# A change to a kernel

A Trainium2 kernel in raw Bass. Each change is traced through the code before it is run; then its result is given, and at the end why.

## The inputs

From the reference program:

~~~python
kernel_name = 'mk_perceiver_d1_seqx_r2_420c5b'
~~~

The reference program's inputs, by name, type and shape:

~~~text
x: float32 [8, 64, 512]
ctx_1024: float32 [8, 1601, 512]
L0_xattn_Wq: float32 [512, 512]
L0_xattn_Wk: float32 [512, 512]
L0_xattn_Wv: float32 [512, 512]
L0_xattn_gru_wih: float32 [1536, 512]
L0_xattn_gru_whh: float32 [1536, 512]
L0_xattn_gru_bih: float32 [1536]
L0_xattn_gru_bhh: float32 [1536]
L0_xattn_slot_norm_w: float32 [512]
L0_xattn_input_norm_w: float32 [512]
L0_attn_Wqkv: float32 [1536, 512]
L0_attn_bqkv: float32 [1536]
L0_attn_Wo: float32 [512, 512]
L0_attn_bo: float32 [512]
L0_ffn_router_w: float32 [512, 8]
L0_ffn_router_b: float32 [8]
L0_ffn_routed_w1: float32 [8, 512, 256]
L0_ffn_routed_w3: float32 [8, 512, 256]
L0_ffn_routed_w2: float32 [8, 256, 512]
L0_ffn_shared_w1: float32 [2, 512, 256]
L0_ffn_shared_w3: float32 [2, 512, 256]
L0_ffn_shared_w2: float32 [2, 256, 512]
~~~

## The kernel

This version passes the check below. Parts that the changes do not touch are left out, as marked.

~~~python
from contextlib import ExitStack
import concourse.bass as bass
from concourse import mybir
F32 = mybir.dt.float32
F16 = mybir.dt.float16
BF16 = mybir.dt.bfloat16
I32 = mybir.dt.int32
ALU = mybir.AluOpType
ACT = mybir.ActivationFunctionType
AX = mybir.AxisListType.X
P = 128
B, K, D, M = 8, 64, 512, 1601
DC = D // P
# ... lines 14 to 17 left out
ITERS = 3
# ... lines 19 to 21 left out
ROWS = B * K
RT = ROWS // P
WS = 128.0
# ... lines 25 to 29 left out
HD = D // HC
HG = HC // 4
NJ = 3 * HG
GB = 8
HEAD_SCALE = float(HD) ** -0.5
NE, NS = 8, 2
# ... lines 36 to 41 stand in the diff
    def __call__(self, ins):
        self.n += 1
        ins.then_inc(self.sem, 1)
        return self.n
    def after(self, n):
        self.eng.wait_ge(self.sem, self.base + n)
def rsqrt(dve, st, v, y, t):
    st.after(st(dve.tensor_scalar(y.bitcast(I32), v.bitcast(I32), -0.5, MAGIC, ALU.mult, ALU.add)))
    for _ in range(3):
# ... lines 51 to 53 left out
def root_seed(dve, st, v, y, ready):
    dve.tensor_scalar(y.bitcast(I32), v.bitcast(I32), -0.5, MAGIC, ALU.mult, ALU.add).then_inc(ready, 1)
# ... lines 56 to 74 left out
def normalise(dve, st, src, dst, mv, small, ready):
    var, rstd, tmp = (small[:, j] for j in range(3))
    st.after(st(dve.tensor_scalar(var, mv[:, :, 1], LN_EPS, None, ALU.add)))
    rsqrt(dve, st, var, rstd, tmp)
    for t in range(RT):
        dve.tensor_scalar(dst[:, t], src[:, t], mv[:, t, 0:1], rstd[:, t:t + 1], ALU.subtract,
                          ALU.mult).then_inc(ready, 1)
def split_passes(lhs, rhs):
    return [(lhs(0), rhs(0)), (lhs(0), rhs(1)), (lhs(1), rhs(0))]
def words(buf):
    return buf[:].rearrange("p c m -> p (c m)").bitcast(F32)
# ... lines 86 to 95 left out
def recurrence(nc, c, dram, slots, rows, big, e):
    cleared = []
    with ExitStack() as ctx:
        def sb(name, shape, dt=F32):
            return ctx.enter_context(nc.sbuf_tensor(name, shape, dt))
        def sem(name):
            cleared.append(nc.alloc_semaphore(name=name))
            return cleared[-1]
# ... lines 104 to 118 left out
        ctxT = big.ctxT
# ... lines 120 to 174 left out
        consts_done, picks, zeroed = sem("consts_done"), sem("picks"), sem("zeroed")
# ... lines 176 to 178 left out
        folded, folded_f32, folded_hi, folded_lo = (sem(n) for n in ("folded", "folded_f32", "folded_hi", "folded_lo"))
# ... lines 180 to 198 left out
        updated, u_split, gated = sems("updated"), sems("u_split"), sems("gated")
        rz_tanh, cand_sum, cand_tanh, h_new = sems("rz_tanh"), sems("cand_sum"), sems("cand_tanh"), sems("h_new")
        dve_done, pool_done = sem("s_dve_done"), sem("s_pool_done")
        NF = DC + DC * 3
        ROUNDS = ITERS * PAIRS + 1
# ... lines 204 to 225 left out
        block = ctx.enter_context(nc.Block())
        @block.sync
        def _(sp):
# ... lines 229 to 268 left out
            for g, (first, end, highs, lows) in enumerate(((0, 16, 9, 7), (16, 2 * GC, GC, GC))):
# ... lines 270 to 274 left out
                sp.dma_start_transpose(whhT[:, first:end].rearrange("p a c m -> p (a c) m"),
                                       whh_halves[:, first:end].rearrange("p s d -> p (s d)")).then_inc(whh_turned[g], 16)
            sp.wait_ge(folded, NF)
# ... lines 278 to 291 left out
            sp.dma_start(rows, dram.x.rearrange("b k d -> (b k) d").rearrange("(t p) d -> p t d", p=P)).then_inc(big.x_in, 16)
            for n in range(2):
                sp.wait_ge(stored[n], 16 * (PAIRS - 1))
            sp.dma_start(slots[:, 0:RT - 1].rearrange("p t c r -> p (t c r)"),
                         res_d[:, 0:RT - 1].rearrange("p t c n k -> p (t c n k)")).then_inc(big.res_in, 16)
            sp.wait_ge(scored[0], PAIRS * ITERS)
# ... lines 298 to 305 stand in the diff
                pool.dma_start(vec_rows[at:at + DC, :], src.rearrange("(c p) -> c p", p=P)).then_inc(vec_in, 16)
            pool.memset(c.ident32[:], 0.0).then_inc(consts_done, 1)
            pool.memset(c.ones32[:], 1.0).then_inc(consts_done, 1)
            pool.memset(bias_rows, 0.0).then_inc(zeroed, 1)
            pool.wait_ge(consts_done, 2)
            pool.affine_select(out=c.ident32[:], in_=c.ident32[:], compare_op=ALU.not_equal, fill=1.0,
                               base=0, pattern=[[-1, P]], channel_multiplier=1).then_inc(consts_done, 1)
            pool.memset(tail[:], 0.0).then_inc(zeroed, 1)
            pool.wait_ge(zeroed, 2)
            bih, bhh = (b.rearrange("(c p) -> c p", p=P) for b in (dram.gru_bih, dram.gru_bhh))
            for half in range(2):
                at = 32 * half
                for dst, src in ((0, bih[0:2 * DC]), (2 * DC, bhh[0:2 * DC]), (4 * DC, bhh[2 * DC:GC]), (5 * DC, bih[2 * DC:GC])):
                    pool.dma_start(bias_rows[at + dst:at + dst + src.shape[0], :], src).then_inc(bias_in, 16)
# ... lines 320 to 322 left out
            for part, (first, others) in enumerate(((0, (2 * DC, 32, 32 + 2 * DC)), (4 * DC, (32 + 4 * DC,)))):
                pool.tensor_copy(c.pick[:, part], one_of(first)).then_inc(picks, 1)
# ... lines 325 to 352 left out
        def _(act):
# ... lines 354 to 365 left out
            def turned_block(t):
                act.wait_ge(turned, t + 1)
                act.activation(wihT[:, 0, :, t * P:(t + 1) * P], turn_bank(t).rearrange("p (c g) -> p c g", c=DC), ACT.Copy,
                               scale=WS).then_inc(turned_hi, 1)
            def x_out(t):
# ... lines 371 to 729 left out
        def _(pe):
            def turn(t):
                if t % DC == 0:
                    pe.wait_ge(wih_in[t // DC], 16)
                if t >= 4:
                    pe.wait_ge(turned_lo, t - 3)
                for dc in range(DC):
                    mm = pe.transpose(turn_bank(t)[:, dc * P:(dc + 1) * P], wih_raw[:, t, dc * P:(dc + 1) * P], c.ident32[:])
                mm.then_inc(turned, 1)
# ... lines 739 to 782 left out
            def hidden(n, a, b):
                chunks([gate_cols(n, g) for g in range(a, b)],
                       lambda i, dc, o: whhT[:, (whh_lo_at if i else whh_hi_at)(a + o), dc], hs[n], False)
# ... lines 786 to 828 left out
            def one_round(r):
                both = r + 1 < ROUNDS
# ... lines 831 to 888 left out
    nc.clear_and_free_semaphores(cleared)
    nc.all_engine_barrier()
def wqkv_rows(big):
    return words(big.ctxT[0])[:, 0:NJ * D].rearrange("p (j d) -> p j d", j=NJ)
def load_wqkv(sp, dram, big):
    w_rows = dram.Wqkv.rearrange("(i ii s e) d -> ii s e i d", i=HG, ii=4, s=3)
# ... lines 895 to 901 stand in the diff
        def sem(name):
            return ctx.enter_context(nc.semaphore("p_" + name))
        bank = ctx.enter_context(nc.psum_tensor("p_bank", [P, 8, 512], F32))
        xn = slots.rearrange("p t c r -> p t (c r)")
        xT = sb("p_xT", [P, 2, DC, ROWS], F16)
        raw = wqkv_rows(big)
        wo_raw = sb("p_wo_raw", [P, DC, D])
        bias_rows = sb("p_bias_rows", [NJ, P])
        bias = sb("p_bias", [P, NJ])
# ... lines 911 to 916 stand in the diff
                "turned_hi", "turned_lo", "b_turned", "b_out", "projected", "proj_out", "moved", "dve_done"))
        def turned_dst(j, part):
            if j < NJ:
                return wT[:, part, :, j * P:(j + 1) * P]
            return woT[:, part, :, (j - NJ) * P:(j - NJ + 1) * P]
        b_rows = dram.bqkv.rearrange("(i ii s e) -> s i ii e", i=HG, ii=4, s=3)
        AHEAD = DC
        block = ctx.enter_context(nc.Block())
# ... lines 925 to 935 stand in the diff
                act.dma_start(bias_rows[HG * s:HG * s + HG, :].rearrange("i (ii e) -> i ii e", ii=4),
                              b_rows[s]).then_inc(b_in, 16)
            def turned_high(j):
                act.wait_ge(turned, j + 1)
                act.activation(turned_dst(j, 0), bank[:, 4 + j % 4, :].rearrange("p (c g) -> p c g", c=DC),
                               ACT.Copy, scale=WS).then_inc(turned_hi, 1)
            for j in range(AHEAD):
                turned_high(j)
            for t in range(RT):
                act.wait_ge(x_turned, t + 1)
                act.copy(xT[:, 0, :, t * P:(t + 1) * P], bank[:, t, :].rearrange("p (c r) -> p c r", c=DC)).then_inc(x_hi, 1)
            act.wait_ge(b_out, 1)
            for j in range(NJ):
                turned_high(j + AHEAD)
                act.wait_ge(projected, j + 1)
                act.activation(raw[:, j, :], bank[:, j % 4, :], ACT.Identity, bias=bias[:, j:j + 1],
                               scale=1.0 / WS).then_inc(proj_out, 1)
        @block.vector
        def _(dve):
            st = Steps(dve, dve_done)
            dve.wait_ge(big.x_in, 16)
# ... lines 957 to 961 left out
            def turned_low(j):
                dve.wait_ge(turned_hi, j + 1)
                dve.scalar_tensor_tensor(turned_dst(j, 1), bank[:, 4 + j % 4, :].rearrange("p (c g) -> p c g", c=DC),
                                         WS, turned_dst(j, 0), ALU.mult, ALU.subtract).then_inc(turned_lo, 1)
# ... lines 966 to 976 left out
        def _(pe):
# ... lines 978 to 983 left out
            def turn(j):
                if j >= 4:
                    pe.wait_ge(turned_lo, j - 3)
                if j == NJ:
                    pe.wait_ge(wo_in, 16)
                src = raw[:, j] if j < NJ else wo_raw[:, j - NJ]
                for dc in range(DC):
                    mm = pe.transpose(bank[:, 4 + j % 4, dc * P:(dc + 1) * P], src[:, dc * P:(dc + 1) * P], c.ident32[:])
                mm.then_inc(turned, 1)
# ... lines 993 to 1014 left out
def head_attention(nc, c, dram, slots, rows, folded, woT, big, ex):
    qT, kT, vT = folded
    with ExitStack() as ctx:
        def sb(name, shape, dt=F32):
            return ctx.enter_context(nc.sbuf_tensor(name, shape, dt))
        def sem(name):
            return ctx.enter_context(nc.semaphore("t_" + name))
# ... lines 1022 to 1024 left out
        yb = ctx.enter_context(nc.psum_tensor("t_y", [P, 512], F32))
# ... lines 1026 to 1044 left out
        block = ctx.enter_context(nc.Block())
        @block.sync
        def _(sp):
            for ii in range(4):
                sp.dma_start(vT[:, ii:HC:4, :], wqkv_rows(big)[32 * ii:32 * ii + 32, 2 * HG:3 * HG, :]).then_inc(v_moved, 16)
            sp.dma_start(bo_row[:], dram.bo.partition_broadcast(P)).then_inc(bo_in, 16)
            for t in range(RT):
                sp.wait_ge(vals_out, 4 * (t + 1))
                for ii in range(4):
                    sp.dma_start(valsT[32 * ii:32 * ii + 32, :, t * P:(t + 1) * P],
                                 vals[:, ii:HC:4, t * P:(t + 1) * P]).then_inc(moved[t], 16)
        @block.gpsimd
        def _(pool):
            pool.memset(prob, 0.0).then_inc(zeroed, 1)
# ... lines 1059 to 1169 left out
        def _(pe):
# ... lines 1171 to 1195 left out
            def values(k):
# ... lines 1197 to 1205 left out
            def project(t):
                pe.wait_ge(vals_lo, t + 1)
                if t >= 1:
                    pe.wait_ge(y_out, t)
# ... lines 1210 to 1214 left out
                mm.then_inc(y_done, 1)
            scores(0)
            scores(1)
            for k in range(B):
# ... lines 1219 to 1221 left out
                    scores(k + 2)
                if k >= 4 and k % 2 == 0:
                    project((k - 4) // 2)
# ... lines 1225 to 1237 stand in the diff
            return ctx.enter_context(nc.sbuf_tensor(name, shape, dt))
# ... lines 1239 to 1422 stand in the diff
                    mm = pe.transpose(yb[:, t, dc * P:(dc + 1) * P], xn[:, t, dc * P:(dc + 1) * P], c.ident32[:])
                mm.then_inc(x_turned, 1)
            pe.wait_ge(x_out, RT)
# ... lines 1426 to 1490 stand in the diff
                     Wqkv, bqkv, Wo, bo, router_w, router_b, routed_w1, routed_w3, routed_w2,
                     shared_w1, shared_w3, shared_w2, out):
    dram = Named()
    dram.x, dram.ctx, dram.Wq, dram.Wk, dram.Wv = x, ctx_1024, Wq, Wk, Wv
    dram.gru_wih, dram.gru_whh, dram.gru_bih, dram.gru_bhh = gru_wih, gru_whh, gru_bih, gru_bhh
    dram.slot_norm_w, dram.input_norm_w = slot_norm_w, input_norm_w
    dram.Wqkv, dram.bqkv, dram.Wo, dram.bo = Wqkv, bqkv, Wo, bo
    dram.router_w, dram.router_b = router_w, router_b
    dram.routed, dram.shared = (routed_w1, routed_w3, routed_w2), (shared_w1, shared_w3, shared_w2)
    with ExitStack() as ctx:
        def sb(name, shape, dt):
            return ctx.enter_context(nc.sbuf_tensor(name, shape, dt))
        def sem(name):
            return ctx.enter_context(nc.semaphore(name))
        c = Named()
        c.ident32, c.ones32 = sb("ident32", [P, P], F32), sb("ones32", [P, P], F32)
        c.bias16 = sb("bias16", [P, P], F16)
        c.pick = sb("pick", [P, 2, 2 * DC], F16)
        big = Named()
        big.ctxT = [sb(f"ctxT{n}", [P, HALVES * DC, P], F16) for n in range(2)]
        big.last = sb("unit2", [P, HALVES, D], F16)
        in_last = big.last[:].rearrange("p s d -> p (s d)").bitcast(F32)
        rows = in_last[:, 0:RT * D].rearrange("p (t d) -> p t d", t=RT)
        slots = in_last[:, RT * D:2 * RT * D].rearrange("p (t c r) -> p t c r", t=RT, c=DC)
        big.wqkv_in = sem("wqkv_in")
# ... lines 1516 to 1526 stand in the diff
            wqkvT = folded[2][:].rearrange("p c t -> p (c t)").bitcast(F16)[:, 0:2 * DC * G3]\
# ... lines 1528 to 1534 stand in the diff
        'L0_xattn_gru_bih', 'L0_xattn_gru_bhh', 'L0_xattn_slot_norm_w', 'L0_xattn_input_norm_w', 'L0_attn_Wqkv',
        'L0_attn_bqkv', 'L0_attn_Wo', 'L0_attn_bo', 'L0_ffn_router_w', 'L0_ffn_router_b', 'L0_ffn_routed_w1',
        'L0_ffn_routed_w3', 'L0_ffn_routed_w2', 'L0_ffn_shared_w1', 'L0_ffn_shared_w3', 'L0_ffn_shared_w2']
_OUTS = [((8, 64, 512), 'float32')]
def kernel(**inputs):
# ... lines 1540 to 1545 left out
    for name in _INS:
        a = _np.ascontiguousarray(inputs[name])
        arrays[f"in_{name}_dram"] = a
        args.append(nc.dram_tensor(f"in_{name}_dram", a.shape, _mybir.dt.from_np(a.dtype), kind="ExternalInput").ap())
    for i, (shape, dtype) in enumerate(_OUTS):
        dt = _mybir.dt.from_np(_np.dtype(dtype))
        args.append(nc.dram_tensor(f"out_{i}_dram", shape, dt, kind="ExternalOutput").ap())
    perceiver_kernel(nc, *args)
    r = _run(nc, [arrays], core_ids=[0])
    got = tuple(r.results[0][f"out_{i}_dram"] for i in range(len(_OUTS)))
    return got[0]
~~~

## The check

Each version is built for the chip and then run in the instruction-level simulator with its race detector on. The run must end, and the outputs must be finite and agree with the reference within bounds. A version can fail by a data race, a semaphore race, a deadlock, NaN or inf, wrong values, a read of memory that it has not written, or a refusal by the build. The simulator fills memory that was never written with NaN and refuses most reads of bytes that still belong to an earlier tile. The race detector takes semaphore waits and drains, with what follows from them, as order. Queue order serves between TensorE's matmuls and transposes, except in the row-tile case below; on another engine it does not order a compute instruction's write after an earlier compute instruction's read, whatever the distance. It also counts as data races, when nothing orders them, two engines on one PSUM bank and 32-partition quadrant, reads included; two matmuls from different row tiles of one tiling mode into one bank and quadrant; and two Pool instructions in which different Q7 cores both read or both write the same 16 partitions, the cores being counted from each operand's start partition. A wait on an engine's compute instruction covers its earlier compute instructions. Most reads of SBUF or PSUM bytes last written under another tensor's name are refused, padding included.

## Change 1, to the kernel above

~~~diff
--- before.py
+++ after.py
@@ -36,6 +36,8 @@
 HH = 2
 GS = 4.0
 MAGIC = 1597463007.0
+CHUNKS = DC + HH
+NB = (2 * ROWS) // P + NE - 1
 class Steps:
     def __init__(self, eng, sem):
         self.eng, self.sem, self.base, self.n = eng, sem, 0, 0
@@ -298,8 +300,7 @@
             load_wqkv(sp, dram, big)
             sp.wait_ge(scored[1], PAIRS * ITERS)
             for n in range(NS):
-                load_w13(sp, dram.shared, n, e, n)
-                load_w2(sp, dram.shared, n, e, n)
+                load_expert(sp, dram.shared, n, e.raw[n], e.shared_in[n])
         @block.gpsimd
         def _(pool):
             for at, src in ((0, dram.slot_norm_w), (DC, dram.input_norm_w)):
@@ -895,7 +896,7 @@
     for s in range(3):
         for ii in range(4):
             sp.dma_start(wqkv_rows(big)[32 * ii:32 * ii + 32, HG * s:HG * s + HG, :], w_rows[ii, s]).then_inc(big.wqkv_in, 16)
-def project_qkv(nc, c, dram, slots, rows, folded, wT, woT, big):
+def project_qkv(nc, c, dram, slots, rows, folded, wT, woT, big, e):
     with ExitStack() as ctx:
         def sb(name, shape, dt=F32):
             return ctx.enter_context(nc.sbuf_tensor(name, shape, dt))
@@ -911,6 +912,8 @@
         stats = sb("p_stats", [P, RT, 6])
         mv = sb("p_mv", [P, RT, 2])
         small = sb("p_small", [P, 3, RT])
+        nothing = sb("p_nothing", [P, 2 * D], F16)
+        cleared = sem("cleared")
         wo_in, b_in, h_rows, x_rows, xn_ready, x_turned, x_hi, x_lo, turned, turned_hi, turned_lo, \
             b_turned, b_out, projected, proj_out, moved, dve_done = (sem(n) for n in (
                 "wo_in", "b_in", "h_rows", "x_rows", "xn_ready", "x_turned", "x_hi", "x_lo", "turned",
@@ -925,11 +928,16 @@
         @block.sync
         def _(sp):
             sp.dma_start(wo_raw[:], dram.Wo.rearrange("(c p) d -> p c d", p=P)).then_inc(wo_in, 16)
+            sp.wait_ge(cleared, 1)
+            sp.dma_start(e.xg_d.rearrange("(b p) d -> p b d", p=P), nothing[:].unsqueeze(1).to_broadcast([P, NB, 2 * D])).then_inc(e.zeroed, 16)
             for s in range(2):
                 sp.wait_ge(proj_out, HG * (s + 1))
                 for ii in range(4):
                     sp.dma_start(folded[s][:, ii:HC:4, :], raw[32 * ii:32 * ii + 32, HG * s:HG * s + HG, :]).then_inc(moved, 16)
             sp.wait_ge(moved, 8 * 16)
+        @block.gpsimd
+        def _(pool):
+            pool.memset(nothing[:], 0.0).then_inc(cleared, 1)
         @block.scalar
         def _(act):
             for s in range(3):
@@ -1225,13 +1233,12 @@
                 values(k)
             project(RT - 2)
             project(RT - 1)
-def load_w13(eng, weights, ex, e, slot):
+def load_expert(eng, weights, ex, dst, landed):
     for j in range(2):
-        src = weights[j][bass.ds(ex, 1)].rearrange("a (c p) n -> (a p) c n", p=P)
-        eng.dma_start(e.raw[:, slot, j].rearrange("p (c n) -> p c n", c=src.shape[1]), src).then_inc(e.w13_in[slot], 16)
-def load_w2(eng, weights, ex, e, slot):
-    src = weights[2][bass.ds(ex, 1)].rearrange("a (c p) n -> (a p) c n", p=P)
-    eng.dma_start(e.raw[:, slot, 2].rearrange("p (c n) -> p c n", c=src.shape[1]), src).then_inc(e.w2_in[slot], 16)
+        eng.dma_start(dst[:, 0:DC * D].rearrange("p (c n) -> p c n", c=DC)[:, :, j * HH * P:(j + 1) * HH * P],
+                      weights[j][ex].rearrange("(c p) n -> p c n", p=P)).then_inc(landed, 16)
+    eng.dma_start(dst[:, DC * D:CHUNKS * D].rearrange("p (c n) -> p c n", c=HH),
+                  weights[2][ex].rearrange("(c p) n -> p c n", p=P)).then_inc(landed, 16)
 def experts(nc, c, dram, rows, out, e):
     with ExitStack() as ctx:
         def sb(name, shape, dt=F32):
@@ -1239,184 +1246,311 @@
         def sem(name):
             return ctx.enter_context(nc.semaphore("e_" + name))
         yb = ctx.enter_context(nc.psum_tensor("e_y", [P, RT, D], F32))
-        hid = ctx.enter_context(nc.psum_tensor("e_hid", [P, 2, HH, ROWS], F32))
-        xn = sb("e_xn", [P, RT, D])
-        xT = sb("e_xT", [P, DC, ROWS])
-        xs = sb("e_xs", [P, 2, DC, ROWS], F16)
+        hid = ctx.enter_context(nc.psum_tensor("e_hid", [P, 2, D], F32))
+        gTb = ctx.enter_context(nc.psum_tensor("e_gTb", [P, D], F32))
+        route = ctx.enter_context(nc.psum_tensor("e_route", [P, D], F32))
+        wall = sb("e_wall", [P, 2 * CHUNKS * NE + 3, D], F16)
+        ws = sb("e_ws", [P, NS, 2, CHUNKS, D], F16)
+        in_0, in_1, in_2 = e.free
+        xn, xT = (in_0[:, j * RT * D:(j + 1) * RT * D] for j in range(2))
+        xn, xT = xn.rearrange("p (t d) -> p t d", t=RT), xT.rearrange("p (c r) -> p c r", c=DC)
+        x16 = in_0[:, 2 * RT * D:3 * RT * D].bitcast(F16).rearrange("p (t i d) -> p t i d", t=RT, i=2)
+        shared_raw = e.raw
+        got = in_1[:, 0:2 * RT * D].rearrange("p (j t d) -> p j t d", j=2, t=RT)
+        ysb = in_1[:, 2 * RT * D:3 * RT * D].rearrange("p (b d) -> p b d", b=RT)
+        xs = in_2[:, 0:RT * D].bitcast(F16).rearrange("p (i c r) -> p i c r", i=2, c=DC)
+        xg = in_2[:, RT * D:2 * RT * D].bitcast(F16).rearrange("p (b c r) -> p b c r", b=4, c=2 * DC)
+        g32 = in_2[:, 2 * RT * D:2 * RT * D + 2 * HH * P].rearrange("p (b h) -> p b h", b=2)
+        th = in_0[:, 3 * RT * D:].rearrange("p (b h) -> p b h", b=2)
+        gs = in_1[:, 3 * RT * D:].bitcast(F16).rearrange("p (b i h r) -> p b i h r", b=2, i=2, h=HH)
         small = sb("e_small", [P, 3, RT])
         rw = sb("e_rw", [P, DC, NE])
         rb_row = sb("e_rb_row", [P, NE])
         rank = sb("e_rank", [P, NE])
-        lg = sb("e_lg", [P, RT, NE])
-        key = sb("e_key", [P, RT, NE])
-        pick1 = sb("e_pick1", [P, RT, NE])
-        pick2 = sb("e_pick2", [P, RT, NE])
-        rest = sb("e_rest", [P, RT, NE])
+        lg, key, rest, place, both = (sb("e_" + n, [P, RT, NE]) for n in ("lg", "key", "rest", "place", "both"))
+        pick = [sb(f"e_pick{j}", [P, RT, NE]) for j in range(2)]
         col = sb("e_col", [P, 4, RT])
-        gT = sb("e_gT", [NE, 2, ROWS], F16)
-        sel = sb("e_sel", [NE, NE, P], F16)
-        gate_row = sb("e_gate_row", [P, NE, ROWS])
-        raw = e.raw
-        ws = sb("e_ws", [P, 2, 2, 3, 1024], F16)
-        th = sb("e_th", [P, HH * ROWS])
-        gs = sb("e_gs", [P, 2, 2, HH, ROWS], F16)
-        x_ready, x_turned, x_out, x_hi, x_lo, r_in, routed, gexp_in, gexp_out, gates_out, g_turned, gT_hi, gT_lo, \
-            spread, spread_out, w13_hi, w13_lo, w2_hi, w2_lo, hid_done, tanhd, hid_read, g_f32, g_hi, g_lo, y_done, y_last, y_out, o_out, \
-            consts, dve_done = (sem(n) for n in (
-                "x_ready", "x_turned", "x_out", "x_hi", "x_lo", "r_in", "routed", "gexp_in", "gexp_out",
-                "gates_out", "g_turned", "gT_hi", "gT_lo", "spread", "spread_out", "w13_hi", "w13_lo", "w2_hi", "w2_lo", "hid_done", "tanhd",
-                "hid_read", "g_f32", "g_hi", "g_lo", "y_done", "y_last", "y_out", "o_out", "consts", "dve_done"))
-        def experts_in_turn(eng, base, body):
-            for n in range(NS):
-                body(n, 0, n % 2, n, False)
-            with eng.Fori(0, NE // 2 - 1) as i:
-                base(i)
-                for u in range(2):
-                    body(NS + 2 * i + u, i + 1, u, 2 * i + u, True)
-            base(NE // 2 - 1)
-            for u in range(2):
-                body(NS + NE - 2 + u, NE // 2, u, NE - 2 + u, True)
-        def left(n, ahead):
-            return not isinstance(n, int) or n + ahead < NS + NE
+        gates = sb("e_gates", [P, 2, RT])
+        earlier = sb("e_earlier", [P, P])
+        count = sb("e_count", [P, NE])
+        sums = [sb(f"e_sums{j}", [P, 2 * NE]) for j in range(2)]
+        where = sb("e_where", [P, 2, RT])
+        where_i = sb("e_where_i", [P, 2, RT], I32)
+        block_no = sb("e_block_no", [P, NB])
+        past = sb("e_past", [P, NB, NE])
+        owner = sb("e_owner", [P, NB])
+        owner_i = sb("e_owner_i", [P, NB], I32)
+        y_d = nc.dram_tensor("y_scratch", [NB * P, D], F32)
+        x_ready, x_turned, x_out, x_hi, x_lo, r_in, x16_hi, x16_lo, routed, consts, picked, counted, gexp_in, gexp_out, gates_out, \
+            placed, owned, scattered, ws_hi, ws_lo, wall_hi, wall_lo, hid_done, tanhd, g_done, g_turned, gs_hi, gs_lo, \
+            down_done, shared_out, y_copied, summed, o_out, dve_done = (sem(n) for n in (
+                "x_ready", "x_turned", "x_out", "x_hi", "x_lo", "r_in", "x16_hi", "x16_lo", "routed", "consts", "picked", "counted",
+                "gexp_in", "gexp_out", "gates_out", "placed", "owned", "scattered", "ws_hi", "ws_lo", "wall_hi", "wall_lo",
+                "hid_done", "tanhd", "g_done", "g_turned", "gs_hi", "gs_lo", "down_done", "shared_out", "y_copied", "summed", "o_out",
+                "dve_done"))
+        wall_in = [sem(f"wall_in{n}") for n in range(NE)]
+        xg_in = [sem(f"xg_in{s}") for s in range(4)]
+        y_stored = [sem(f"y_stored{s}") for s in range(RT)]
+        got_in = [sem(f"got_in{t}") for t in range(RT)]
+        NSB = NS * RT
+        NALL = NSB + NB
+        NW = NE * CHUNKS
+        def wall_raw(n):
+            return wall[:, 2 * n + 3:2 * n + 5].rearrange("p s d -> p (s d)").bitcast(F32)
+        def wall_half(reg, i, chunk):
+            span = wall[:, 3 * i:3 * i + 2 * NW].rearrange("p (n s) d -> p n s d", s=2 * CHUNKS)
+            return span[:, bass.ds(reg, 1), 2 * chunk].rearrange("p a d -> p (a d)")
+        def chunks_in(b):
+            return (min(CHUNKS * b, NW), min(CHUNKS * (b + 1), NW))
         block = ctx.enter_context(nc.Block())
         @block.sync
         def _(sp):
             sp.dma_start(rw[:], dram.router_w.rearrange("(c p) n -> p c n", p=P)).then_inc(r_in, 16)
             sp.dma_start(rb_row[:], dram.router_b.partition_broadcast(P)).then_inc(r_in, 16)
-            with sp.Fori(0, NE // 2) as i:
-                for u in range(2):
-                    n = NS + 2 * i + u
-                    sp.wait_ge(w13_lo, n - 1)
-                    load_w13(sp, dram.routed, 2 * i + u, e, u)
-                    sp.wait_ge(w2_lo, n - 1)
-                    load_w2(sp, dram.routed, 2 * i + u, e, u)
+            for n in range(NE):
+                load_expert(sp, dram.routed, n, wall[:, 2 * CHUNKS * n + 3:2 * CHUNKS * (n + 1) + 3].rearrange("p s d -> p (s d)").bitcast(F32),
+                            wall_in[n])
+            sp.wait_ge(scattered, 2 * RT * 16)
+            for k in range(NB):
+                if k >= 4:
+                    sp.wait_ge(hid_done, NSB + k - 3)
+                sp.dma_start_transpose(xg[:, k % 4], e.xg_d[k * P:(k + 1) * P, :]).then_inc(xg_in[k % 4], 16)
             for t in range(RT):
-                sp.wait_ge(y_out, t + 1)
+                sp.wait_ge(summed, t + 1)
                 sp.dma_start(out.rearrange("b k d -> (b k) d")[t * P:(t + 1) * P, :], rows[:, t]).then_inc(o_out, 16)
             sp.wait_ge(o_out, 16 * RT)
         @block.gpsimd
         def _(pool):
             for n in range(NE):
                 pool.memset(rank[:, n:n + 1], float(NE - n)).then_inc(consts, 1)
+            for k in range(NB):
+                pool.memset(block_no[:, k:k + 1], float(k)).then_inc(consts, 1)
+            for j in range(2):
+                pool.memset(sums[j][:], 0.0).then_inc(consts, 1)
+            pool.affine_select(out=earlier[:], in_=c.ones32[:], compare_op=ALU.is_gt, fill=0.0,
+                               base=0, pattern=[[1, P]], channel_multiplier=-1).then_inc(consts, 1)
+            pool.wait_ge(e.zeroed, 16)
+            pool.wait_ge(x16_hi, 1)
+            pool.wait_ge(x16_lo, 1)
+            pool.wait_ge(placed, 1)
+            for t in range(RT):
+                for j in range(2):
+                    pool.indirect_dma_start(e.xg_d[:, :], bass.IndirectOffsetOnAxis(where_i[:, j, t:t + 1], axis=0),
+                                            x16[:, t].rearrange("p i d -> p (i d)"), None).then_inc(scattered, 16)
+            for s in range(RT):
+                pool.wait_ge(y_stored[s], 16 * len(range(s, NB, RT)))
+            pool.wait_ge(ws_lo, NS)
+            pool.wait_ge(ws_hi, NS)
+            for t in range(RT):
+                for j in range(2):
+                    pool.indirect_dma_start(got[:, j, t], None, y_d[:, :],
+                                            bass.IndirectOffsetOnAxis(where_i[:, j, t:t + 1], axis=0)).then_inc(got_in[t], 16)
         @block.scalar
         def _(act):
-            def high_w13(n, turn, slot):
-                act.wait_ge(e.w13_in[slot], (turn + 1) * 32)
-                if not isinstance(n, int) or n >= 2:
-                    act.wait_ge(hid_done, n - 1)
-                act.activation(ws[:, slot, 0, 0:2], raw[:, slot, 0:2], ACT.Copy, scale=WS).then_inc(w13_hi, 1)
-            def high_w2(n, turn, slot):
-                act.wait_ge(e.w2_in[slot], (turn + 1) * 16)
-                if not isinstance(n, int) or n >= 2:
-                    act.wait_ge(y_done, n - 1)
-                act.activation(ws[:, slot, 0, 2], raw[:, slot, 2], ACT.Copy, scale=WS).then_inc(w2_hi, 1)
-            high_w13(0, 0, 0)
-            high_w2(0, 0, 0)
+            def shared_high(s):
+                act.wait_ge(e.shared_in[s], 48)
+                act.activation(ws[:, s, 0].rearrange("p c d -> p (c d)"), shared_raw[s], ACT.Copy, scale=WS).then_inc(ws_hi, 1)
+            def wall_high(first, end):
+                for n in range(first, end):
+                    if n % CHUNKS == 0:
+                        act.wait_ge(wall_in[n // CHUNKS], 48)
+                    if n >= 2:
+                        act.wait_ge(wall_lo, n - 1)
+                    act.activation(wall[:, 2 * n], wall_raw(n), ACT.Copy, scale=WS).then_inc(wall_hi, 1)
+            def tanh_of(b):
+                act.wait_ge(hid_done, b + 1)
+                if b >= 2:
+                    act.wait_ge(g_done, b - 1)
+                act.activation(th[:, b % 2], hid[:, b % 2, 0:HH * P], ACT.Tanh, scale=0.5 / WS).then_inc(tanhd, 1)
+            def turned_high(b):
+                act.wait_ge(g_turned, b + 1)
+                if b >= 2:
+                    act.wait_ge(down_done, b - 1)
+                act.copy(gs[:, b % 2, 0], gTb[:, 0:HH * P].rearrange("p (h r) -> p h r", h=HH)).then_inc(gs_hi, 1)
+            def y_out(k):
+                act.wait_ge(down_done, NSB + k + 1)
+                if k == 0:
+                    act.wait_ge(ws_lo, NS)
+                if k >= RT:
+                    act.wait_ge(y_stored[k % RT], 16 * (k // RT))
+                act.activation(ysb[:, k % RT], yb[:, k % RT], ACT.Copy, scale=1.0 / (WS * GS)).then_inc(y_copied, 1)
+                act.wait_ge(y_copied, k + 1)
+                act.dma_start(y_d[k * P:(k + 1) * P, :], ysb[:, k % RT]).then_inc(y_stored[k % RT], 16)
+            shared_high(0)
             for t in range(RT):
                 act.wait_ge(x_turned, t + 1)
                 act.copy(xT[:, :, t * P:(t + 1) * P], yb[:, t, :].rearrange("p (c r) -> p c r", c=DC)).then_inc(x_out, 1)
             act.wait_ge(x_out, RT)
-            act.copy(xs[:, 0], xT[:]).then_inc(x_hi, 1)
-            high_w13(1, 0, 1)
-            act.wait_ge(gexp_in, 1)
-            act.activation(lg[:], lg[:], ACT.Exp).then_inc(gexp_out, 1)
-            def gates_spread(n):
-                act.wait_ge(spread, n + 1)
-                act.activation(gate_row[:, n], yb[:, (n + 2) % RT, :], ACT.Copy,
-                               scale=0.5 / (WS * WS)).then_inc(spread_out, 1)
-            def expert(n, turn, slot, ex, is_routed):
-                act.wait_ge(hid_done, n + 1)
-                if not isinstance(n, int) or n >= 1:
-                    act.wait_ge(g_lo, n)
-                act.activation(th[:], hid[:, 0].rearrange("p c t -> p (c t)"), ACT.Tanh, scale=0.5 / WS).then_inc(tanhd, 1)
-                if isinstance(n, int) and n == 0:
-                    act.wait_ge(g_turned, 1)
-                    act.activation(gT[:, 0], yb[0:NE, 1, :], ACT.Copy, scale=GS).then_inc(gT_hi, 1)
-                    for m in range(NE):
-                        gates_spread(m)
-                act.wait_ge(g_f32, n + 1)
-                act.copy(gs[:, slot, 0], th[:].rearrange("p (c t) -> p c t", c=HH)).then_inc(g_hi, 1)
-                if left(n, 1):
-                    high_w2(n + 1, turn + slot, 1 - slot)
-                if left(n, 2):
-                    high_w13(n + 2, turn + 1, slot)
-            experts_in_turn(act, lambda i: None, expert)
+            act.copy(xs[:, 0], xT).then_inc(x_hi, 1)
+            act.wait_ge(x_ready, RT)
+            act.copy(x16[:, :, 0], xn).then_inc(x16_hi, 1)
+            for b in range(NALL + 2):
+                if b == 1:
+                    shared_high(1)
+                if b == 2:
+                    act.wait_ge(gexp_in, 1)
+                    act.activation(col[:, 2], col[:, 2], ACT.Exp).then_inc(gexp_out, 1)
+                if b < NALL:
+                    tanh_of(b)
+                if 1 <= b <= NALL:
+                    turned_high(b - 1)
+                if b >= NSB + 2:
+                    y_out(b - NSB - 2)
+                wall_high(*chunks_in(b))
         @block.vector
         def _(dve):
             st = Steps(dve, dve_done)
-            normalise(dve, st, rows, xn, e.mv, small, x_ready)
-            def low_w13(n, slot):
-                dve.wait_ge(w13_hi, n + 1)
-                dve.scalar_tensor_tensor(ws[:, slot, 1, 0:2], raw[:, slot, 0:2], WS, ws[:, slot, 0, 0:2], ALU.mult,
-                                         ALU.subtract).then_inc(w13_lo, 1)
-            def low_w2(n, slot):
-                dve.wait_ge(w2_hi, n + 1)
-                dve.scalar_tensor_tensor(ws[:, slot, 1, 2], raw[:, slot, 2], WS, ws[:, slot, 0, 2], ALU.mult,
-                                         ALU.subtract).then_inc(w2_lo, 1)
-            low_w13(0, 0)
-            dve.wait_ge(x_hi, 1)
-            dve.tensor_tensor(xs[:, 1], xT[:], xs[:, 0], ALU.subtract).then_inc(x_lo, 1)
-            st(dve.tensor_copy(sel[:], c.ident32[0:NE, 0:NE].unsqueeze(2).to_broadcast([NE, NE, P])))
-            dve.wait_ge(r_in, 32)
-            dve.wait_ge(routed, 1)
-            dve.wait_ge(consts, NE)
+            def shared_low(s):
+                dve.wait_ge(ws_hi, s + 1)
+                dve.scalar_tensor_tensor(ws[:, s, 1].rearrange("p c d -> p (c d)"), shared_raw[s], WS, ws[:, s, 0].rearrange("p c d -> p (c d)"),
+                                         ALU.mult, ALU.subtract).then_inc(ws_lo, 1)
+            def wall_low(first, end):
+                for n in range(first, end):
+                    dve.wait_ge(wall_hi, n + 1)
+                    dve.scalar_tensor_tensor(wall[:, 2 * n + 3], wall_raw(n), WS, wall[:, 2 * n], ALU.mult, ALU.subtract).then_inc(wall_lo, 1)
+            def gated(b):
+                dve.wait_ge(tanhd, b + 1)
+                t = th[:, b % 2]
+                st.after(st(dve.scalar_tensor_tensor(t, t, 1.0, hid[:, b % 2, 0:HH * P], ALU.add, ALU.mult)))
+                if b >= 2:
+                    dve.wait_ge(g_turned, b - 1)
+                dve.scalar_tensor_tensor(g32[:, b % 2], t, 0.5 * GS / (WS * WS), hid[:, b % 2, HH * P:2 * HH * P], ALU.mult, ALU.mult)\
+                    .then_inc(g_done, 1)
+            def turned_low(b):
+                dve.wait_ge(gs_hi, b + 1)
+                dve.tensor_tensor(gs[:, b % 2, 1], gTb[:, 0:HH * P].rearrange("p (h r) -> p h r", h=HH), gs[:, b % 2, 0], ALU.subtract)\
+                    .then_inc(gs_lo, 1)
+            def shared_sum(t):
+                dve.wait_ge(down_done, RT * (NS - 1) + t + 1)
+                dve.scalar_tensor_tensor(rows[:, t], yb[:, t], 1.0 / (WS * GS), rows[:, t], ALU.mult, ALU.add).then_inc(shared_out, 1)
             def wide(a):
                 return a.unsqueeze(2).to_broadcast([P, RT, NE])
             ranks = rank[:].unsqueeze(1).to_broadcast([P, RT, NE])
-            st.after(st(dve.tensor_tensor(lg[:], yb[:, 0, 0:RT * NE].rearrange("p (t n) -> p t n", n=NE),
-                                          rb_row[:].unsqueeze(1).to_broadcast([P, RT, NE]), ALU.add)))
-            def first_largest(values, largest, pick):
+            def first_largest(values, largest, chosen):
                 st.after(st(dve.tensor_reduce(largest, values, AX, ALU.max)))
                 st.after(st(dve.tensor_tensor(key[:], values, wide(largest), ALU.is_equal)))
                 st.after(st(dve.tensor_tensor(key[:], key[:], ranks, ALU.mult)))
                 st.after(st(dve.tensor_reduce(col[:, 3], key[:], AX, ALU.max)))
-                st.after(st(dve.tensor_tensor(pick, key[:], wide(col[:, 3]), ALU.is_equal)))
-            first_largest(lg[:], col[:, 0], pick1[:])
-            st.after(st(dve.scalar_tensor_tensor(rest[:], pick1[:], -1e30, lg[:], ALU.mult, ALU.add)))
-            first_largest(rest[:], col[:, 1], pick2[:])
-            st.after(st(dve.tensor_tensor(pick1[:], pick1[:], pick2[:], ALU.add)))
-            dve.tensor_tensor(lg[:], lg[:], wide(col[:, 0]), ALU.subtract).then_inc(gexp_in, 1)
-            dve.wait_ge(gexp_out, 1)
-            st.after(st(dve.tensor_tensor(lg[:], lg[:], pick1[:], ALU.mult)))
-            st.after(st(dve.tensor_reduce(col[:, 2], lg[:], AX, ALU.add)))
-            st.after(st(dve.reciprocal(col[:, 2], col[:, 2])))
-            dve.tensor_tensor(lg[:], lg[:], wide(col[:, 2]), ALU.mult).then_inc(gates_out, 1)
-            low_w13(1, 1)
-            low_w2(0, 0)
-            before = st.n
-            def expert(n, turn, slot, ex, is_routed):
-                dve.wait_ge(tanhd, n + 1)
-                h1, h3 = (hid[:, j].rearrange("p c t -> p (c t)") for j in range(2))
-                st.after(st(dve.scalar_tensor_tensor(th[:], th[:], 1.0, h1, ALU.add, ALU.mult)))
-                if isinstance(n, int) and n == 0:
-                    dve.wait_ge(gT_hi, 1)
-                    dve.scalar_tensor_tensor(gT[:, 1], yb[0:NE, 1, :], GS, gT[:, 0], ALU.mult, ALU.subtract).then_inc(gT_lo, 1)
-                if is_routed:
-                    dve.tensor_tensor(th[:], th[:], h3, ALU.mult).then_inc(hid_read, 1)
-                    dve.wait_ge(hid_read, n + 1)
-                    gr = gate_row[:, bass.ds(ex, 1)].rearrange("p a t -> p (a t)").unsqueeze(1).to_broadcast([P, HH, ROWS])
-                    dve.tensor_tensor(th[:].rearrange("p (c t) -> p c t", c=HH), th[:].rearrange("p (c t) -> p c t", c=HH),
-                                      gr, ALU.mult).then_inc(g_f32, 1)
-                else:
-                    dve.scalar_tensor_tensor(th[:], th[:], 0.5 * GS / (WS * WS), h3, ALU.mult, ALU.mult).then_inc(hid_read, 1)
-                    dve.wait_ge(hid_read, n + 1)
-                    dve.nop().then_inc(g_f32, 1)
-                if left(n, 1):
-                    low_w2(n + 1, 1 - slot)
-                dve.wait_ge(g_hi, n + 1)
-                dve.tensor_tensor(gs[:, slot, 1], th[:].rearrange("p (c t) -> p c t", c=HH), gs[:, slot, 0],
-                                  ALU.subtract).then_inc(g_lo, 1)
-                if left(n, 2):
-                    low_w13(n + 2, slot)
-            def between(i):
-                st.base, st.n = before + NS + 2 * i, 0
-            experts_in_turn(dve, between, expert)
+                st.after(st(dve.tensor_tensor(chosen, key[:], wide(col[:, 3]), ALU.is_equal)))
+            def choose():
+                dve.wait_ge(r_in, 32)
+                dve.wait_ge(routed, 1)
+                dve.wait_ge(consts, NE + NB + 3)
+                st.after(st(dve.tensor_tensor(lg[:], route[:, 0:RT * NE].rearrange("p (t n) -> p t n", n=NE),
+                                              rb_row[:].unsqueeze(1).to_broadcast([P, RT, NE]), ALU.add)))
+                first_largest(lg[:], col[:, 0], pick[0][:])
+                st.after(st(dve.scalar_tensor_tensor(rest[:], pick[0][:], -1e30, lg[:], ALU.mult, ALU.add)))
+                first_largest(rest[:], col[:, 1], pick[1][:])
+                dve.tensor_tensor(both[:], pick[0][:], pick[1][:], ALU.add).then_inc(picked, 1)
+                dve.tensor_tensor(col[:, 2], col[:, 1], col[:, 0], ALU.subtract).then_inc(gexp_in, 1)
+            def weigh():
+                dve.wait_ge(gexp_out, 1)
+                st.after(st(dve.tensor_scalar(gates[:, 0], col[:, 2], 1.0, None, ALU.add)))
+                st.after(st(dve.reciprocal(gates[:, 0], gates[:, 0])))
+                st.after(st(dve.tensor_tensor(gates[:, 1], gates[:, 0], col[:, 2], ALU.mult)))
+            def find_places():
+                def right(a, back):
+                    return a[:, NE - back:2 * NE - back]
+                prefix = route[:, 2 * RT * NE:3 * RT * NE].rearrange("p (t n) -> p t n", n=NE)
+                total = route[:, 3 * RT * NE:3 * RT * NE + NE]
+                dve.wait_ge(counted, 1)
+                st.after(st(dve.tensor_scalar(count[:], total, 0.0, None, ALU.add)))
+                blocks = right(sums[0], 0)
+                st.after(st(dve.tensor_scalar(blocks, count[:], 0.5, None, ALU.is_gt)))
+                for i in range(1, RT):
+                    st.after(st(dve.scalar_tensor_tensor(blocks, count[:], i * P + 0.5, blocks, ALU.is_gt, ALU.add)))
+                for step, (src, dst) in enumerate(((0, 1), (1, 0), (0, 1))):
+                    st.after(st(dve.tensor_tensor(right(sums[dst], 0), right(sums[src], 0), right(sums[src], 1 << step), ALU.add)))
+                st.after(st(dve.scalar_tensor_tensor(place[:], right(sums[1], 1).unsqueeze(1).to_broadcast([P, RT, NE]), float(P), prefix,
+                                                     ALU.mult, ALU.add)))
+                for j in range(2):
+                    st.after(st(dve.tensor_tensor(key[:], pick[j][:], place[:], ALU.mult)))
+                    st.after(st(dve.tensor_reduce(where[:, j], key[:], AX, ALU.add)))
+                dve.tensor_copy(where_i[:], where[:]).then_inc(placed, 1)
+                st.after(st(dve.tensor_tensor(past[:], right(sums[1], 0).unsqueeze(1).to_broadcast([P, NB, NE]),
+                                              block_no[:].unsqueeze(2).to_broadcast([P, NB, NE]), ALU.is_le)))
+                st.after(st(dve.tensor_reduce(owner[:], past[:], AX, ALU.add)))
+                st.after(st(dve.tensor_scalar(owner[:], owner[:], NE - 1.0, None, ALU.min)))
+                dve.tensor_copy(owner_i[:], owner[:]).then_inc(owned, 1)
+            normalise(dve, st, rows, xn, e.mv, small, x_ready)
+            shared_low(0)
+            dve.wait_ge(x_hi, 1)
+            dve.tensor_tensor(xs[:, 1], xT, xs[:, 0], ALU.subtract).then_inc(x_lo, 1)
+            choose()
+            dve.wait_ge(x16_hi, 1)
+            dve.tensor_tensor(x16[:, :, 1], xn, x16[:, :, 0], ALU.subtract).then_inc(x16_lo, 1)
+            for b in range(NALL + 2):
+                if b == 2:
+                    find_places()
+                    shared_low(1)
+                if b == 4:
+                    weigh()
+                if b < NALL:
+                    gated(b)
+                if 1 <= b <= NALL:
+                    turned_low(b - 1)
+                if RT * (NS - 1) + 2 <= b < RT * NS + 2:
+                    shared_sum(b - 2 - RT * (NS - 1))
+                wall_low(*chunks_in(b))
             for t in range(RT):
-                dve.wait_ge(y_last, t + 1)
-                dve.scalar_tensor_tensor(rows[:, t], yb[:, t, :], 1.0 / (WS * GS), rows[:, t], ALU.mult,
-                                         ALU.add).then_inc(y_out, 1)
+                dve.wait_ge(got_in[t], 32)
+                dve.wait_ge(shared_out, t + 1)
+                st.after(st(dve.scalar_tensor_tensor(rows[:, t], got[:, 0, t], gates[:, 0, t:t + 1], rows[:, t], ALU.mult, ALU.add)))
+                dve.scalar_tensor_tensor(rows[:, t], got[:, 1, t], gates[:, 1, t:t + 1], rows[:, t], ALU.mult, ALU.add).then_inc(summed, 1)
         @block.tensor
         def _(pe):
+            owner_of = [None] * NB
+            def know(k):
+                if k < NB:
+                    if k == 0:
+                        pe.wait_ge(owned, 1)
+                    owner_of[k] = pe.value_load(owner_i[0:1, k:k + 1], min_val=0, max_val=NE - 1)
+            def up(b):
+                if b >= 2:
+                    pe.wait_ge(g_done, b - 1)
+                k, (s, t) = b - NSB, divmod(b, RT)
+                if k < 0:
+                    pe.wait_ge(ws_hi, s + 1)
+                    pe.wait_ge(ws_lo, s + 1)
+                else:
+                    if k == 0:
+                        pe.wait_ge(wall_hi, NW)
+                        pe.wait_ge(wall_lo, NW)
+                    pe.wait_ge(xg_in[k % 4], 16 * (k // 4 + 1))
+                n = 0
+                for dc in range(DC):
+                    def x_half(i):
+                        return xs[:, i, dc, t * P:(t + 1) * P] if k < 0 else xg[:, k % 4, DC * i + dc]
+                    def w_half(i):
+                        return ws[:, s, i, dc] if k < 0 else wall_half(owner_of[k], i, dc)
+                    for a, w in split_passes(x_half, w_half):
+                        mm = pe.matmul(hid[:, b % 2], a, w, start=(n == 0), stop=(n == 3 * DC - 1))
+                        n += 1
+                mm.then_inc(hid_done, 1)
+            def turn(b):
+                pe.wait_ge(g_done, b + 1)
+                if b >= 1:
+                    pe.wait_ge(gs_lo, b)
+                for h in range(HH):
+                    mm = pe.transpose(gTb[:, h * P:(h + 1) * P], g32[:, b % 2, h * P:(h + 1) * P], c.ident32[:])
+                mm.then_inc(g_turned, 1)
+            def down(b):
+                pe.wait_ge(gs_hi, b + 1)
+                pe.wait_ge(gs_lo, b + 1)
+                k, (s, t) = b - NSB, divmod(b, RT)
+                if 0 <= k < RT:
+                    pe.wait_ge(shared_out, k + 1)
+                if k >= RT:
+                    pe.wait_ge(y_copied, k - RT + 1)
+                n = 0
+                for h in range(HH):
+                    def w_half(i):
+                        return ws[:, s, i, DC + h] if k < 0 else wall_half(owner_of[k], i, DC + h)
+                    for a, w in split_passes(lambda i: gs[:, b % 2, i, h], w_half):
+                        mm = pe.matmul(yb[:, t if k < 0 else k % RT], a, w, start=(n == 0 and (s == 0 or k >= 0)), stop=(n == 3 * HH - 1),
+                                       skip_group_check=True)
+                        n += 1
+                mm.then_inc(down_done, 1)
             for t in range(RT):
                 pe.wait_ge(x_ready, t + 1)
                 for dc in range(DC):
@@ -1426,65 +1560,32 @@
             pe.wait_ge(r_in, 32)
             for t in range(RT):
                 for dc in range(DC):
-                    mm = pe.matmul(yb[:, 0, t * NE:(t + 1) * NE], xT[:, dc, t * P:(t + 1) * P], rw[:, dc],
+                    mm = pe.matmul(route[:, t * NE:(t + 1) * NE], xT[:, dc, t * P:(t + 1) * P], rw[:, dc],
                                    start=(dc == 0), stop=(dc == DC - 1))
             mm.then_inc(routed, 1)
-            def hidden(n, slot):
-                pe.wait_ge(w13_hi, n + 1)
-                pe.wait_ge(w13_lo, n + 1)
-                if not (isinstance(n, int) and n == 0):
-                    pe.wait_ge(hid_read, n)
-                for j in range(2):
-                    for hc in range(HH):
-                        k = 0
-                        for dc in range(DC):
-                            at = dc * HH * P + hc * P
-                            for a, b in split_passes(lambda i: ws[:, slot, i, j, at:at + P], lambda i: xs[:, i, dc, :]):
-                                mm = pe.matmul(hid[:, j, hc, :], a, b, start=(k == 0), stop=(k == 3 * DC - 1))
-                                k += 1
-                mm.then_inc(hid_done, 1)
-            def down(n, slot, first, last):
-                pe.wait_ge(w2_hi, n + 1)
-                pe.wait_ge(w2_lo, n + 1)
-                pe.wait_ge(g_hi, n + 1)
-                pe.wait_ge(g_lo, n + 1)
-                for t in range(RT):
-                    k = 0
-                    for hc in range(HH):
-                        for a, b in split_passes(lambda i: gs[:, slot, i, hc, t * P:(t + 1) * P],
-                                                 lambda i: ws[:, slot, i, 2, hc * D:(hc + 1) * D]):
-                            mm = pe.matmul(yb[:, t, :], a, b, start=(first and k == 0), stop=(last and k == 5),
-                                           skip_group_check=True)
-                            k += 1
-                    if last:
-                        mm.then_inc(y_last, 1)
-                if not last:
-                    mm.then_inc(y_done, 1)
             pe.wait_ge(x_hi, 1)
             pe.wait_ge(x_lo, 1)
-            hidden(0, 0)
-            pe.wait_ge(gates_out, 1)
-            for t in range(RT):
-                mm = pe.transpose(yb[0:NE, 1, t * P:(t + 1) * P], lg[:, t], c.ident32[:])
-            mm.then_inc(g_turned, 1)
-            pe.wait_ge(gT_lo, 1)
-            def spread_gates(n):
-                if n >= RT:
-                    pe.wait_ge(spread_out, n - RT + 1)
-                for i in range(2):
-                    mm = pe.matmul(yb[:, (n + 2) % RT, :], sel[:, n, :], gT[:, i], start=(i == 0), stop=(i == 1))
-                mm.then_inc(spread, 1)
-            for n in range(NE):
-                spread_gates(n)
-            hidden(1, 1)
-            pe.wait_ge(spread_out, NE)
-            down(0, 0, True, False)
-            with pe.Fori(0, NE // 2) as i:
-                for u in range(2):
-                    n = NS + 2 * i + u
-                    hidden(n, u)
-                    down(n - 1, (u + 1) % 2, False, False)
-            down(NS + NE - 1, 1, False, True)
+            for b in range(NALL + 2):
+                if b < NALL:
+                    up(b)
+                if b == 1:
+                    pe.wait_ge(picked, 1)
+                    at = 2 * RT * NE
+                    pe.matmul(route[:, at:at + RT * NE], earlier[:], both[:].rearrange("p t n -> p (t n)"), start=True, stop=True,
+                              skip_group_check=True)
+                    for t in range(RT - 1):
+                        pe.matmul(route[:, at + (t + 1) * NE:at + RT * NE], c.ones32[:],
+                                  both[:, t].unsqueeze(1).to_broadcast([P, RT - 1 - t, NE]), start=False, stop=True, skip_group_check=True)
+                    for t in range(RT):
+                        mm = pe.matmul(route[:, at + RT * NE:at + (RT + 1) * NE], c.ones32[:], both[:, t], start=False, stop=True,
+                                       skip_group_check=True)
+                    mm.then_inc(counted, 1)
+                if 1 <= b <= NALL:
+                    turn(b - 1)
+                if b >= 2:
+                    down(b - 2)
+                if b >= NSB - 2:
+                    know(b - NSB + 2)
 class Named:
     pass
 def perceiver_kernel(nc, x, ctx_1024, Wq, Wk, Wv, gru_wih, gru_whh, gru_bih, gru_bhh, slot_norm_w, input_norm_w,
@@ -1516,11 +1617,13 @@
         big.x_in = sem("x_again_in")
         big.res_in = sem("res_in")
         e = Named()
-        e.raw = words(big.ctxT[1])[:, 0:6 * 1024].rearrange("p (s j n) -> p s j n", s=2, j=3)
+        e.free = (words(big.ctxT[0]), words(big.ctxT[1]), in_last[:, RT * D:])
+        e.raw = [e.free[1][:, n * CHUNKS * D:(n + 1) * CHUNKS * D] for n in range(NS)]
+        e.xg_d = nc.dram_tensor("xg_scratch", [NB * P, 2 * D], F16)
+        e.zeroed = sem("e_zeroed")
         e.stats = sb("e_stats", [P, RT, 6], F32)
         e.mv = sb("e_mv", [P, RT, 2], F32)
-        e.w13_in = [sem(f"w13_in{slot}") for slot in range(2)]
-        e.w2_in = [sem(f"w2_in{slot}") for slot in range(2)]
+        e.shared_in = [sem(f"shared_in{n}") for n in range(NS)]
         recurrence(nc, c, dram, slots, rows, big, e)
         with ExitStack() as inner:
             folded = [inner.enter_context(nc.sbuf_tensor(name, [P, HC, ROWS], F32)) for name in ("qT", "kT", "vT")]
@@ -1528,7 +1631,7 @@
                 .rearrange("p (s c g) -> p s c g", s=2, c=DC)
             folded = [f[0:HD] for f in folded]
             woT = inner.enter_context(nc.sbuf_tensor("woT", [P, 2, DC, D], F16))
-            project_qkv(nc, c, dram, slots, rows, folded, wqkvT, woT, big)
+            project_qkv(nc, c, dram, slots, rows, folded, wqkvT, woT, big, e)
             head_attention(nc, c, dram, slots, rows, folded, woT, big, e)
         experts(nc, c, dram, rows, out, e)
 _INS = ['x', 'ctx_1024', 'L0_xattn_Wq', 'L0_xattn_Wk', 'L0_xattn_Wv', 'L0_xattn_gru_wih', 'L0_xattn_gru_whh',
~~~

### Trace

1. Hunks in order.
 - Constants: CHUNKS = 6, NB = 1024/128 + 7 = 15.
 - Recurrence, sync: `load_expert` fills `e.raw[n]`, semaphore `e.shared_in[n]`.
 - `project_qkv`: new `p_nothing`, `cleared`; Pool memset; SP zero-fills `e.xg_d`, increments `e.zeroed`.
 - `load_expert` replaces `load_w13` and `load_w2`.
 - `experts`: new PSUM split (yb, hid, gTb, route), `wall`, `ws`, views on the ctxT and unit2 buffers, routing by scatter and gather, new semaphores, all five engine programs.
 - Top: `e.free`, `e.raw`, `xg_scratch`, `e.zeroed`; `e` passed on.

2. Do the views fit? `slots` and `rows` need 4096 words of unit2. With HALVES = 26, each buffer has 6656 words, 26624 bytes. in_0: xn, xT, x16 take 6144, th 512: exact. in_1: got 4096, ysb 2048, gs 512: exact. in_2 has 4608: xs 2048, xg 2048, g32 512: exact. `e.raw` ends at 6144. HALVES is unprinted, but the reshapes of th and gs need exactly these sizes.

3. Space in `experts`: ident32, ones32, bias16, pick 1312; three big buffers 79872; stats and mv 128; sum 81312. wall 99 x 1024 = 101376, ws 24576, small tensors about 2628. Total 209892 of about 212,800 bytes; about thirty paddings of under 32 bytes still fit. PSUM: 4 + 2 + 1 + 1 = 8 banks.

4. `wall`: chunk n is raw in slots 2n+3, 2n+4; high goes to 2n, low to 2n+3. Does high(n) destroy unread raw? Slot 2n is the second slot of raw n-2; `act.wait_ge(wall_lo, n - 1)` covers it. Low writes behind its own ascending fp32 reads. `wall_half` reads 3i + 12e + 2c, the same slots. Last chunk 47: high 94, low 97, raw to 98 of 99.

5. Pipeline, b = 0: PE `up(0)` needs ws_hi/ws_lo 1, x_hi, x_lo; all come before the loops. VectorE first runs `choose`, with consts 8 + 15 + 2 + 1 = 26 = NE + NB + 3. Then tanhd 1, gated, and wall chunks 0 to 5 alternate with ScalarE. b = 1: PE waits picked, given in `choose`. b = 2: `find_places` needs counted, issued by PE at b = 1. b = 6 to 9: `shared_sum(0..3)` waits down_done 5 to 8, and `down(8)` at b = 10 needs shared_out 1. b = 24: `y_out(14)` waits down_done 23, given by `down(22)`. No cycle appears.

6. Buffer reuse in the middle, b = 10: `up(10)` waits g_done 9, so hid bank 0 has been read for b = 8. g32 waits g_turned 9. th waits g_done 9. gs high waits `down_done, b - 1`. gTb waits gs_lo. ScalarE and VectorE follow each other on hid and gTb through tanhd and gs_hi, so no bank is shared at once.

7. Route bank: VectorE's logits read ends before picked. PE then starts at column 64 with start=True, which clears the bank's bits; columns 96:104 therefore overwrite first and accumulate after. `earlier` keeps 1 where i > p, an exclusive prefix. VectorE reads only after counted. Each VectorE instruction takes one PSUM input.

8. Values: block counts use thresholds 0.5, 128.5, 256.5, 384.5, and at most 15 blocks arise. The three shift steps end in sums[1]; its column 7 is zero by memset. Gates 1/(1+e) and e/(1+e) are the top-two softmax. Scales: GS on g, WS on weights, removed by 1/(WS*GS). The values look right.

9. Scratch traffic: transposes wait scattered 128 = 8 x 16. xg slot k%4 waits hid_done NSB + k - 3, the finish of block k-4. All 15 blocks of y_d are stored, and the gather waits every `y_stored`. got lies over shared raw; Pool waits ws_hi and ws_lo. ysb over raw[1] waits ws_lo. The runtime index goes through `value_load` after owned. Eight scatters write distinct rows, after `pool.wait_ge(e.zeroed, 16)`.

10. Who holds `p_nothing` until its DMA ends? SP issues `sp.dma_start(e.xg_d..., nothing[:]...)).then_inc(e.zeroed, 16)`, then ends with `sp.wait_ge(moved, 8 * 16)`. e.zeroed is waited on only in `experts`. Leaving `project_qkv` frees `p_nothing` with the read unproved. The moved DMAs are later on the same SP queue, but the Trainium skill's DMA page says completion is not FIFO per issuing engine; each completion semaphore proves only its own transfer.

11. Do later writes hit those bytes? Base of both inner scopes: 81312 + 3 x 32768 + 8192 = 187808, with HC = 16 from the 32-row moves. In `project_qkv`, xT 8192, wo_raw 8192, bias_rows 512, bias 48, stats 96, mv 32, small 48 put `p_nothing` at about offset 17120 to 19168. `head_attention` allocates from the same base. Its allocation lines are mostly left out. The printed lines show `bo_row` (2048 if fp32), a valsT of 4 x 512 per partition (8192 if fp32) and a `vals_lo` step whose f16 halves would take another 8192; that is 18432, past 17120, if none is a view. An overlap is likely, not proved. A write there has no wait on e.zeroed before it.

12. Could the block's end close step 10? A barrier after engines finish does not by itself show this SP DMA's completion, and the kernel's own final wait on moved points the same way. No printed line orders the read.

13. Weighing: the routed pipeline, its reuse and its arithmetic close. The open fault is the read of `p_nothing` left in flight across the scope end, against attention writes that likely reuse its bytes. It would be met first, before `experts` begins, as a data race. It would pass only if attention stays below offset 17120 or the detector takes SP queue order for DMA completion. The forecast leans to a data race, with real doubt.

Verdict before the run: it fails with a data race (chance of passing: 45 in 100).

### Result

The version passed the check. It also gave the right result on a Trainium2 chip.

## Why change 1 passed

A near version deadlocked:

~~~text
DeadlockException: Deadlock detected!
simulate(): machine quiescent with 6 timeline(s) still parked — deadlock:
  Core 0: ACT waits for PE, PE waits for ACT.
  Core 0: ACT is stuck at I-21237 (EventSemaphore, just before kernel.py:1364): e_hid_done (Sem171) is 8 and must be >= 9. PE I-22130 (Matmult, kernel.py:1527) would add 1, but comes 20 instructions after I-22070, where PE is stuck; 14 more instructions would add to it.
[cut]
~~~

From that version to this one:

~~~diff
--- before.py
+++ after.py
@@ -1302,5 +1302,5 @@
             return span[:, bass.ds(reg, 1), 2 * chunk].rearrange("p a d -> p (a d)")
         def chunks_in(b):
-            return (min(CHUNKS * max(b - 1, 0), NW), min(CHUNKS * b, NW)) if b < NSB + 1 else (NW, NW)
+            return (min(CHUNKS * b, NW), min(CHUNKS * (b + 1), NW))
         block = ctx.enter_context(nc.Block())
         @block.sync
~~~

The change could most easily have broken at the first routed block. `up(8)` has k = 0 and runs `pe.wait_ge(wall_hi, NW)` and `pe.wait_ge(wall_lo, NW)` with NW = 48. `hid_done` reaches 9 only after those waits. ScalarE calls `tanh_of(b)`, which waits `hid_done` b + 1, before `wall_high(*chunks_in(b))` in the same trip. All 48 chunks must therefore be split by the end of trip 7.

`return (min(CHUNKS * b, NW), min(CHUNKS * (b + 1), NW))` does this. Trip 0 takes chunks 0 to 5 and trip 7 takes 42 to 47. Those trips need at most `hid_done` 8 and `tanhd` 8, which the shared blocks supply, and none of their other waits needs a routed block.

The near version's expression gives trip 0 nothing, trip 1 chunks 0 to 5 and trip 8 chunks 42 to 47. ScalarE then waits for `hid_done` 9 with `wall_high` stopped at 42, while PE waits for 48. The message says exactly that `e_hid_done` "is 8 and must be >= 9", with PE stuck before the Matmult that would add 1. It does not name PE's semaphore, which is likely `wall_hi`. The rule comes from the code: each engine runs its waits in program order, so a producer must not stand behind a wait that its consumer feeds only after its own wait for that product.

The trace in hindsight. Step 5 closed with "No cycle appears" after looking at trips 0 to 2, 6 to 10 and 24. It never put `pe.wait_ge(wall_hi, NW)` against the trip in which `chunks_in` reaches 48, which is the wait that the near version could not meet.

Steps 10 to 12 made the forecast wrong. They took from the DMA page only that completion is not FIFO per issuing engine. That caveat is about a later DMA on fewer engines. Here the zero-fill has 128 as the outer dimension on both sides, and each `moved` DMA has 32, so each uses all 16 engines. The Trainium skill's DMA page says that when a later descriptor in one engine's queue completes, an earlier one has finished reading. `sp.wait_ge(moved, 8 * 16)` therefore covers the read of `p_nothing` as well. Step 12's "No printed line orders the read" is false by that rule. So are step 10's "each completion semaphore proves only its own transfer", as far as earlier reads on the same engines go, and step 13's claim that the read is left in flight across the scope end. The overlap in step 11 was only estimated; whether it exists was not run.

To carry over. When work is spread over the trips of a pipelined loop and a consumer waits for its full count, find the producer's last trip and check that the waits ahead of that work do not need anything that the consumer does after that wait. Before calling a same-queue DMA read open, compare the engine counts of both transfers.
